# Reordering of the tensor engine's transposes, gate-logit products and shared-expert products in the first mixture front

A Trainium2 kernel in raw Bass, reviewed for correctness before it was run.

## The reference

~~~python
import numpy as np
import jax
import jax.numpy as jnp
def _softmax(x, axis=-1):
    return jax.nn.softmax(x, axis=axis)
def _gelu(x):
    return jax.nn.gelu(x, approximate=True)
def _silu(x):
    return jax.nn.silu(x)
def _sigmoid(x):
    return jax.nn.sigmoid(x)
def _layernorm(x, axis=-1, eps=1e-05):
    m = jnp.mean(x, axis=axis, keepdims=True)
    v = jnp.var(x, axis=axis, keepdims=True)
    return (x - m) / jnp.sqrt(v + eps)
def _scatter_add(tgt, idx, src, axis=0):
    return tgt.at[idx].add(src)
def _segment_sum(src, seg, n):
    return jax.ops.segment_sum(src, seg, n)
kernel_name = 'mk_seq_preln_d2_jaxref_r8_32ae03'
def setup_inputs(seed: int=0):
    np.random.seed(seed)
    _w = jnp.asarray
    def _L0_attn_setup():
        import jax, jax.numpy as jnp
        import numpy as np
        B, T, FEATS, HEAD = (2, 256, 256, 16)
        DIM_HEAD = FEATS // HEAD
        EPS = float(jnp.finfo(jnp.float32).eps)
        def _rms_norm(u, g):
            return u * jax.lax.rsqrt(jnp.mean(u * u, axis=-1, keepdims=True) + EPS) * g
        key = jax.random.key(seed)
        kx, kw = jax.random.split(key)
        x = jax.random.normal(kx, (B, T, FEATS), dtype=jnp.float32)
        W = jax.random.normal(kw, (FEATS, FEATS), dtype=jnp.float32) / np.sqrt(FEATS)
        g1 = jnp.ones((DIM_HEAD,), dtype=jnp.float32)
        g2 = jnp.ones((DIM_HEAD,), dtype=jnp.float32)
        g3 = jnp.ones((DIM_HEAD,), dtype=jnp.float32)
        return {'x': x, 'W': W, 'g1': g1, 'g2': g2, 'g3': g3}
    _L0_attn_in = _L0_attn_setup()
    def _L0_ffn_setup():
        import jax, jax.numpy as jnp
        import numpy as np
        B, S, D = (2, 512, 256)
        H = 512
        HS = H // 2
        E = 4
        TOPK = 2
        SCALE = 0.02
        def _swiglu(xt, wu, wg, wd):
            return jax.nn.silu(xt @ wu.T) * (xt @ wg.T) @ wd.T
        key = jax.random.key(seed)
        ks = jax.random.split(key, 8)
        return {'x': jax.random.normal(ks[0], (B, S, D), dtype=jnp.float32), 'gate_w': jax.random.normal(ks[1], (E, D), dtype=jnp.float32) * SCALE, 'w1': jax.random.normal(ks[2], (E, H, D), dtype=jnp.float32) * SCALE, 'w3': jax.random.normal(ks[3], (E, H, D), dtype=jnp.float32) * SCALE, 'w2': jax.random.normal(ks[4], (E, D, H), dtype=jnp.float32) * SCALE, 'sw1': jax.random.normal(ks[5], (HS, D), dtype=jnp.float32) * SCALE, 'sw3': jax.random.normal(ks[6], (HS, D), dtype=jnp.float32) * SCALE, 'sw2': jax.random.normal(ks[7], (D, HS), dtype=jnp.float32) * SCALE}
    _L0_ffn_in = _L0_ffn_setup()
    def _L1_attn_setup():
        import jax, jax.numpy as jnp
        import numpy as np
        B, T, D = (4, 512, 256)
        LAYER_ID, N_LAYERS = (0, 12)
        LN_EPS = 1e-05
        def _wkv(w, u, k, v):
            Bb, Tt, Dd = k.shape
            neg_ew = -jnp.exp(w)
            def step(carry, kv):
                aa, bb, pp = carry
                kt, vt = kv
                qt = jnp.maximum(pp, kt + u)
                e1 = jnp.exp(pp - qt)
                e2 = jnp.exp(kt + u - qt)
                out = (e1 * aa + e2 * vt) / (e1 * bb + e2)
                pp_new = jnp.maximum(pp + neg_ew, kt)
                f1 = jnp.exp(pp - pp_new)
                f2 = jnp.exp(kt - pp_new)
                return ((f1 * aa + f2 * vt, f1 * bb + f2, pp_new), out)
            init = (jnp.zeros((Bb, Dd), k.dtype), jnp.zeros((Bb, Dd), k.dtype), jnp.full((Bb, Dd), -1e+38, k.dtype))
            kT = jnp.swapaxes(k, 0, 1)
            vT = jnp.swapaxes(v, 0, 1)
            _, outT = jax.lax.scan(step, init, (kT, vT))
            return jnp.swapaxes(outT, 0, 1)
        key = jax.random.key(seed)
        ks = jax.random.split(key, 9)
        s = 0.02
        x = jax.random.normal(ks[0], (B, T, D), jnp.float32)
        Wk = jax.random.normal(ks[1], (D, D), jnp.float32) * s
        Wv = jax.random.normal(ks[2], (D, D), jnp.float32) * s
        Wr = jax.random.normal(ks[3], (D, D), jnp.float32) * s
        Wo = jax.random.normal(ks[4], (D, D), jnp.float32) * s
        tm_k = jax.random.uniform(ks[5], (1, 1, D), jnp.float32)
        tm_v = jax.random.uniform(ks[6], (1, 1, D), jnp.float32)
        tm_r = jax.random.uniform(ks[7], (1, 1, D), jnp.float32)
        ratio_0_to_1 = LAYER_ID / max(N_LAYERS - 1, 1)
        ratio_1_to_almost_0 = 1.0 - LAYER_ID / N_LAYERS
        i = jnp.arange(D, dtype=jnp.float32)
        time_decay = -5.0 + 8.0 * (i / (D - 1)) ** (0.7 + 1.3 * ratio_0_to_1)
        zigzag = (jnp.arange(D) % 3 - 1).astype(jnp.float32) * ratio_1_to_almost_0
        time_first = jnp.full((D,), jnp.log(jnp.float32(0.3))) + zigzag
        ln_g = jnp.ones((D,), jnp.float32)
        ln_b = jnp.zeros((D,), jnp.float32)
        return {'x': x, 'Wk': Wk, 'Wv': Wv, 'Wr': Wr, 'Wo': Wo, 'tm_k': tm_k, 'tm_v': tm_v, 'tm_r': tm_r, 'time_decay': time_decay, 'time_first': time_first, 'ln_g': ln_g, 'ln_b': ln_b}
    _L1_attn_in = _L1_attn_setup()
    def _L1_ffn_setup():
        import jax, jax.numpy as jnp
        import numpy as np
        NUM_EXPERTS = 8
        TOP_K = 2
        key = jax.random.key(seed)
        ks = jax.random.split(key, 7)
        B, S, H, I, E = (4, 256, 256, 256, NUM_EXPERTS)
        sc = 0.02
        return {'hidden_states': jax.random.normal(ks[0], (B, S, H), dtype=jnp.float32), 'gate_w': jax.random.normal(ks[1], (E, H), dtype=jnp.float32) * sc, 'gate_b': jax.random.normal(ks[2], (E,), dtype=jnp.float32) * sc, 'w1': jax.random.normal(ks[3], (E, 2 * I, H), dtype=jnp.float32) * sc, 'b1': jax.random.normal(ks[4], (E, 2 * I), dtype=jnp.float32) * sc, 'w2': jax.random.normal(ks[5], (E, H, I), dtype=jnp.float32) * sc, 'b2': jax.random.normal(ks[6], (E, H), dtype=jnp.float32) * sc}
    _L1_ffn_in = _L1_ffn_setup()
    _d = {'L0_attn_x': _L0_attn_in['x'], 'L0_attn_W': _L0_attn_in['W'], 'L0_attn_g1': _L0_attn_in['g1'], 'L0_attn_g2': _L0_attn_in['g2'], 'L0_attn_g3': _L0_attn_in['g3'], 'L0_ffn_gate_w': _L0_ffn_in['gate_w'], 'L0_ffn_w1': _L0_ffn_in['w1'], 'L0_ffn_w3': _L0_ffn_in['w3'], 'L0_ffn_w2': _L0_ffn_in['w2'], 'L0_ffn_sw1': _L0_ffn_in['sw1'], 'L0_ffn_sw3': _L0_ffn_in['sw3'], 'L0_ffn_sw2': _L0_ffn_in['sw2'], 'L1_attn_Wk': _L1_attn_in['Wk'], 'L1_attn_Wv': _L1_attn_in['Wv'], 'L1_attn_Wr': _L1_attn_in['Wr'], 'L1_attn_Wo': _L1_attn_in['Wo'], 'L1_attn_tm_k': _L1_attn_in['tm_k'], 'L1_attn_tm_v': _L1_attn_in['tm_v'], 'L1_attn_tm_r': _L1_attn_in['tm_r'], 'L1_attn_time_decay': _L1_attn_in['time_decay'], 'L1_attn_time_first': _L1_attn_in['time_first'], 'L1_attn_ln_g': _L1_attn_in['ln_g'], 'L1_attn_ln_b': _L1_attn_in['ln_b'], 'L1_ffn_gate_w': _L1_ffn_in['gate_w'], 'L1_ffn_gate_b': _L1_ffn_in['gate_b'], 'L1_ffn_w1': _L1_ffn_in['w1'], 'L1_ffn_b1': _L1_ffn_in['b1'], 'L1_ffn_w2': _L1_ffn_in['w2'], 'L1_ffn_b2': _L1_ffn_in['b2']}
    _x0 = _d['L0_attn_x']
    _d['L0_attn_x'] = jax.random.normal(jax.random.fold_in(jax.random.key(seed), 1), (8, 256, 256), dtype=_x0.dtype)
    del _x0
    return _d
def reference(L0_attn_x, L0_attn_W, L0_attn_g1, L0_attn_g2, L0_attn_g3, L0_ffn_gate_w, L0_ffn_w1, L0_ffn_w3, L0_ffn_w2, L0_ffn_sw1, L0_ffn_sw3, L0_ffn_sw2, L1_attn_Wk, L1_attn_Wv, L1_attn_Wr, L1_attn_Wo, L1_attn_tm_k, L1_attn_tm_v, L1_attn_tm_r, L1_attn_time_decay, L1_attn_time_first, L1_attn_ln_g, L1_attn_ln_b, L1_ffn_gate_w, L1_ffn_gate_b, L1_ffn_w1, L1_ffn_b1, L1_ffn_w2, L1_ffn_b2):
    def _L0_attn_ref(x, W, g1, g2, g3):
        import jax, jax.numpy as jnp
        import numpy as np
        B, T, FEATS, HEAD = (2, 256, 256, 16)
        DIM_HEAD = FEATS // HEAD
        EPS = float(jnp.finfo(jnp.float32).eps)
        def _rms_norm(u, g):
            return u * jax.lax.rsqrt(jnp.mean(u * u, axis=-1, keepdims=True) + EPS) * g
        Bb, Tt, C = x.shape
        sqrt_d = jnp.asarray(DIM_HEAD ** 0.5, dtype=x.dtype)
        w = (x @ W.T).reshape(Bb, Tt, HEAD, DIM_HEAD).transpose(0, 2, 1, 3)
        q = _rms_norm(w, g1)
        k = _rms_norm(w, g2)
        v = _rms_norm(w, g3)
        att = jnp.einsum('bhid,bhjd->bhij', q, k) / sqrt_d
        score = jax.nn.softmax(att, axis=-1) + jax.nn.softmax(att, axis=-2)
        y = jnp.einsum('bhij,bhjd->bihd', score, v).reshape(Bb, Tt, C)
        return y @ W
    def _L0_ffn_ref(x, gate_w, w1, w3, w2, sw1, sw3, sw2):
        import jax, jax.numpy as jnp
        import numpy as np
        B, S, D = (2, 512, 256)
        H = 512
        HS = H // 2
        E = 4
        TOPK = 2
        SCALE = 0.02
        def _swiglu(xt, wu, wg, wd):
            return jax.nn.silu(xt @ wu.T) * (xt @ wg.T) @ wd.T
        orig_shape = x.shape
        xt = x.reshape(-1, orig_shape[-1])
        T = xt.shape[0]
        logits = xt @ gate_w.T
        probs = jax.nn.softmax(logits, axis=-1)
        topk_weight, topk_idx = jax.lax.top_k(probs, TOPK)
        rows = jnp.arange(T)[:, None]
        combine = jnp.zeros((T, E), dtype=x.dtype).at[rows, topk_idx].add(topk_weight)
        y = jnp.zeros_like(xt)
        for e in range(E):
            y = y + combine[:, e:e + 1] * _swiglu(xt, w1[e], w3[e], w2[e])
        y = y + _swiglu(xt, sw1, sw3, sw2)
        return y.reshape(orig_shape)
    def _L1_attn_ref(x, Wk, Wv, Wr, Wo, tm_k, tm_v, tm_r, time_decay, time_first, ln_g, ln_b):
        import jax, jax.numpy as jnp
        import numpy as np
        B, T, D = (4, 512, 256)
        LAYER_ID, N_LAYERS = (0, 12)
        LN_EPS = 1e-05
        def _wkv(w, u, k, v):
            Bb, Tt, Dd = k.shape
            neg_ew = -jnp.exp(w)
            def step(carry, kv):
                aa, bb, pp = carry
                kt, vt = kv
                qt = jnp.maximum(pp, kt + u)
                e1 = jnp.exp(pp - qt)
                e2 = jnp.exp(kt + u - qt)
                out = (e1 * aa + e2 * vt) / (e1 * bb + e2)
                pp_new = jnp.maximum(pp + neg_ew, kt)
                f1 = jnp.exp(pp - pp_new)
                f2 = jnp.exp(kt - pp_new)
                return ((f1 * aa + f2 * vt, f1 * bb + f2, pp_new), out)
            init = (jnp.zeros((Bb, Dd), k.dtype), jnp.zeros((Bb, Dd), k.dtype), jnp.full((Bb, Dd), -1e+38, k.dtype))
            kT = jnp.swapaxes(k, 0, 1)
            vT = jnp.swapaxes(v, 0, 1)
            _, outT = jax.lax.scan(step, init, (kT, vT))
            return jnp.swapaxes(outT, 0, 1)
        xs = jnp.pad(x, ((0, 0), (1, 0), (0, 0)))[:, :-1, :]
        xk = x * tm_k + xs * (1.0 - tm_k)
        xv = x * tm_v + xs * (1.0 - tm_v)
        xr = x * tm_r + xs * (1.0 - tm_r)
        k = jnp.einsum('btd,ed->bte', xk, Wk)
        v = jnp.einsum('btd,ed->bte', xv, Wv)
        r = jax.nn.sigmoid(jnp.einsum('btd,ed->bte', xr, Wr))
        wkv = _wkv(time_decay, time_first, k, v)
        mu = jnp.mean(wkv, axis=-1, keepdims=True)
        var = jnp.mean(jnp.square(wkv - mu), axis=-1, keepdims=True)
        ln = (wkv - mu) * jax.lax.rsqrt(var + LN_EPS) * ln_g + ln_b
        rwkv = r * ln
        return jnp.einsum('btd,ed->bte', rwkv, Wo)
    def _L1_ffn_ref(hidden_states, gate_w, gate_b, w1, b1, w2, b2):
        import jax, jax.numpy as jnp
        import numpy as np
        NUM_EXPERTS = 8
        TOP_K = 2
        B, S, H = hidden_states.shape
        x = hidden_states.reshape(-1, H)
        logits = x @ gate_w.T + gate_b
        top_vals, top_idx = jax.lax.top_k(logits, TOP_K)
        routing = jax.nn.softmax(top_vals.astype(jnp.float32), axis=-1).astype(x.dtype)
        out = jnp.zeros_like(x)
        E = w1.shape[0]
        for e in range(E):
            h = x @ w1[e].T + b1[e]
            x_glu = h[:, 0::2]
            x_lin = h[:, 1::2]
            y = x_glu * jax.nn.sigmoid(1.702 * x_glu) * (x_lin + 1.0)
            ye = y @ w2[e].T + b2[e]
            we = jnp.sum(routing * (top_idx == e), axis=-1)
            out = out + ye * we[:, None]
        return out.reshape(B, S, H)
    x = L0_attn_x
    x = x + _L0_attn_ref(_layernorm(x, axis=-1), L0_attn_W, L0_attn_g1, L0_attn_g2, L0_attn_g3)
    x = x + _L0_ffn_ref(_layernorm(x, axis=-1), L0_ffn_gate_w, L0_ffn_w1, L0_ffn_w3, L0_ffn_w2, L0_ffn_sw1, L0_ffn_sw3, L0_ffn_sw2)
    x = x + _L1_attn_ref(_layernorm(x, axis=-1), L1_attn_Wk, L1_attn_Wv, L1_attn_Wr, L1_attn_Wo, L1_attn_tm_k, L1_attn_tm_v, L1_attn_tm_r, L1_attn_time_decay, L1_attn_time_first, L1_attn_ln_g, L1_attn_ln_b)
    x = x + _L1_ffn_ref(_layernorm(x, axis=-1), L1_ffn_gate_w, L1_ffn_gate_b, L1_ffn_w1, L1_ffn_b1, L1_ffn_w2, L1_ffn_b2)
    return x
_drawn_inputs = setup_inputs
def setup_inputs(seed=0):
    import zlib
    import numpy as np
    out = dict(_drawn_inputs(seed))
    spreads = {'L0_attn_g1': (1.0, 0.2),
     'L0_attn_g2': (1.0, 0.2),
     'L0_attn_g3': (1.0, 0.2),
     'L1_attn_ln_g': (1.0, 0.6),
     'L1_attn_ln_b': (0.0, 0.8)}
    factors = {'L0_ffn_gate_w': 8.0,
     'L0_ffn_w1': 8.0,
     'L0_ffn_w3': 8.0,
     'L0_ffn_w2': 8.0,
     'L0_ffn_sw1': 6.039,
     'L0_ffn_sw3': 5.949,
     'L0_ffn_sw2': 6.0,
     'L1_attn_Wk': 2.711,
     'L1_attn_Wr': 4.589,
     'L1_attn_tm_k': 8.0,
     'L1_attn_tm_v': 5.875,
     'L1_attn_tm_r': 8.0,
     'L1_attn_time_decay': 8.0,
     'L1_attn_time_first': 8.0,
     'L1_ffn_gate_w': 2.669,
     'L1_ffn_gate_b': 8.0,
     'L1_ffn_b1': 8.0,
     'L1_ffn_b2': 7.046}
    for name, (base, spread) in spreads.items():
        noise = np.random.default_rng([zlib.crc32(name.encode()), seed]).standard_normal(out[name].shape)
        drawn = base * np.exp(spread * noise) if base else spread * noise
        out[name] = jnp.asarray(drawn.astype(out[name].dtype))
    for name, factor in factors.items():
        out[name] = (out[name] * factor).astype(out[name].dtype)
    return out
~~~

## The kernel before

This version passed the check below.

Parts that the change does not touch are left out, as marked.

~~~python
from contextlib import ExitStack, contextmanager
import numpy as np
import concourse.bass as bass
from concourse import mybir
ALU = mybir.AluOpType
ACT = mybir.ActivationFunctionType
F32 = mybir.dt.float32
F32R = mybir.dt.float32r
AX_X = mybir.AxisListType.X
P = 128
B, T, D = 8, 256, 256
TOK = B * T
NT = TOK // P
KB = D // P
S = T // P
NH, DH = 16, 16
NP = NH // 2
LN_EPS = 1e-5
RMS_EPS = 1.1920928955078125e-07
def f32(ap):
    return ap.bitcast(F32)
def at_least(eng, semaphore, value):
# ... lines 23 to 33 left out
def shared_memory(nc, ctx):
    m = Names()
    sb = lambda name, shape, dt=F32: ctx.enter_context(nc.sbuf_tensor(name, shape, dt))
# ... lines 37 to 51 left out
    m.banks = ctx.enter_context(nc.psum_tensor("banks", [P, 8, 512], F32))
    return m
def attention_phase(nc, m, A, ctx, k, first_inputs):
    SMALL_BOUND = 60.0
    NQ, QH = 4, 4
    NB = QH * S
    SUMS_ON_DVE = NB - S
    I32 = mybir.dt.int32
    sb = lambda name, shape, dt=F32: ctx.enter_context(nc.sbuf_tensor(f"a_{name}", shape, dt))
    sem = lambda name: nc.alloc_semaphore(f"a_{name}")
# ... lines 62 to 642 left out
def mixture_memory(nc, v, ctx, side):
    k = Names()
    sb = lambda name, shape, dt=F32: ctx.enter_context(nc.sbuf_tensor(f"{v.tag}_{name}", shape, dt, side=side))
# ... lines 646 to 653 left out
    k.xn_dram = nc.dram_tensor(f"{v.tag}_xn", [TOK + 1, D], F32).ap()
    k.y_dram = nc.dram_tensor(f"{v.tag}_y", [2 * TOK + v.tiles * P, D], F32).ap()
    return k
def weight_part(nc, v, part, ctx, side):
    sb = lambda name, shape: ctx.enter_context(nc.sbuf_tensor(f"{v.tag}_{name}", shape, F32R, side=side))
    return ([sb(f"w13_{part}{kb}", [P, v.experts, 2 * v.hidden]) for kb in range(KB)],
            [sb(f"w2_{part}{hb}", [P, v.experts, D]) for hb in range(v.hb)])
def weight_units(v, k):
    AT_ONCE = 1024
# ... lines 663 to 675 left out
class Ranking:
    def __init__(self, nc, m, v, k, ctx):
        E, NTL = v.experts, v.tiles
        I32, F16 = mybir.dt.int32, mybir.dt.float16
        sb = lambda name, shape, dt=F32: ctx.enter_context(nc.sbuf_tensor(f"{v.tag}k_{name}", shape, dt))
        sem = lambda name: nc.alloc_semaphore(f"{v.tag}k_{name}")
# ... lines 682 to 695 left out
        self.passed, self.ef = sb("passed", [P, NTL, E]), sb("ef", [P, NTL])
        self.unused, self.neg_spare = sb("unused", [P, NTL]), sb("neg_spare", [P, NTL])
        (self.step, self.exponentials_done, self.picks, self.ranked, self.rows_ready, self.counted, self.named, self.planed,
         self.zeros_ready, self.tiles_known, self.first_plane, self.numbered) = (
            sem(n) for n in "step exponentials_done picks ranked rows_ready counted named planed "
            "zeros_ready tiles_known first_plane numbered".split())
        self.upto_psum, self.count_psum = m.banks[:, 0, 0:E * NT], m.banks[:, 1, 0:E * NT]
        self.named_psum, self.plane_psum = m.banks[:, 2, 0:NTL], m.banks[:, 0, 0:NTL]
    def clear(self, pool):
        pool.memset(self.zeros[:], 0.0).then_inc(self.zeros_ready, 1)
    def lay_out(self, act):
        act.activation(self.token[:], self.m.token[:], ACT.Copy).then_inc(self.numbered, 1)
        act.activation(self.numbers[:], self.m.count_up[:].unsqueeze(2).broadcast_to([P, P, 2 * NT]),
                       ACT.Copy).then_inc(self.numbered, 1)
    def exponentials(self, act):
        act.wait_ge(self.picks, 1)
        act.activation(self.ex[:], self.eq[:], ACT.Exp).then_inc(self.exponentials_done, 1)
        act.activation(self.ex2[:], self.diff[:], ACT.Exp).then_inc(self.exponentials_done, 1)
    def negate(self, act):
        act.wait_ge(self.tiles_known, 1)
        act.activation(self.tile_plane[:], self.tile_oh[:, :, 0:NT], ACT.Copy, scale=-1.0).then_inc(self.first_plane, 1)
    def count(self, pe):
        flat = self.both[:].rearrange("p e t -> p (e t)")
        pe.wait_ge(self.ranked, 1)
        pe.matmul(self.upto_psum, self.m.upper[:], flat, start=True, stop=True)
        pe.matmul(self.count_psum, self.m.ones[:], flat, start=True, stop=True).then_inc(self.counted, 1)
    def list(self, pe):
        pe.wait_ge(self.rows_ready, 1)
        for j in range(2 * NT):
            last = pe.matmul(self.named_psum, self.row_oh[:, :, j], self.tile_tok[:, :, j],
                             start=(j == 0), stop=(j == 2 * NT - 1))
        last.then_inc(self.named, 1)
        pe.wait_ge(self.first_plane, 1)
        for j in range(NT):
            last = pe.matmul(self.plane_psum, self.row_oh[:, :, j], self.tile_plane[:, :, j],
                             start=(j == 0), stop=(j == NT - 1))
        last.then_inc(self.planed, 1)
    def Steps(self, dve):
        return RankSteps(self, dve)
class RankSteps:
    def __init__(self, rank, dve):
        self.k, self.m, self.v, self.t, self.dve, self.done = rank.k, rank.m, rank.v, rank, dve, 0
        E = rank.v.experts
        self.e_last = lambda ap: ap.rearrange("p e t -> p t e")
        self.over_e = lambda ap: ap.unsqueeze(1).broadcast_to([P, E, NT])
        self.over_t = lambda ap: ap.unsqueeze(2).broadcast_to([P, E, NT])
        self.flat = lambda t: t[:].rearrange("p e t -> p (e t)")
    def then(self, ins):
        self.done += 1
        ins.then_inc(self.t.step, 1)
        self.dve.wait_ge(self.t.step, self.done)
    def choose(self, c):
        t, dve, then, over_e = self.t, self.dve, self.then, self.over_e
        source = (self.k.logits, t.lg2)[c]
        then(dve.tensor_reduce(t.mx[:, c, :], self.e_last(source[:]), AX_X, ALU.max))
        then(dve.tensor_tensor(t.eq[:], source[:], over_e(t.mx[:, c, :]), ALU.is_equal))
        then(dve.tensor_tensor(t.eq[:], t.eq[:], self.over_t(self.m.expert_less[self.v.tag][:]), ALU.mult))
        then(dve.tensor_reduce(t.imin[:], self.e_last(t.eq[:]), AX_X, ALU.min))
        then(dve.tensor_tensor(t.oh[:, c], t.eq[:], over_e(t.imin[:]), ALU.is_equal))
        if c == 0:
            then(dve.scalar_tensor_tensor(out=self.flat(t.lg2), in0=t.oh[:, 0].rearrange("p e t -> p (e t)"), scalar=-3e38,
                                          in1=self.flat(self.k.logits), op0=ALU.mult, op1=ALU.add))
    def pair(self):
        t, dve = self.t, self.dve
        dve.tensor_tensor(t.both[:], t.oh[:, 0], t.oh[:, 1], ALU.add).then_inc(t.ranked, 1)
        dve.tensor_tensor(t.diff[:], t.mx[:, 1, :], t.mx[:, 0, :], ALU.subtract)
        dve.tensor_tensor(t.eq[:], self.k.logits[:], self.over_e(t.mx[:, 0, :]), ALU.subtract).then_inc(t.picks, 1)
    def place(self):
        t, dve, then, over_e, over_t, flat = self.t, self.dve, self.then, self.over_e, self.over_t, self.flat
        dve.wait_ge(t.counted, 1)
        dve.wait_ge(t.zeros_ready, 1)
        then(dve.tensor_copy(flat(t.count_of), t.count_psum))
        then(dve.tensor_tensor_scan(flat(t.upto_here), flat(t.count_of), t.zeros[:], 0.0, ALU.add, ALU.add))
        then(dve.tensor_tensor(t.before[:], t.upto_here[:], t.count_of[:], ALU.subtract))
        then(dve.tensor_tensor(t.ne[:], t.upto_here[:, :, NT - 1], t.before[:, :, 0], ALU.subtract))
        then(dve.tensor_tensor(t.full[:], over_t(t.ne[:]), over_e(self.m.group_starts[:]), ALU.is_gt))
        then(dve.tensor_reduce(t.groups_of[:], t.full[:], AX_X, ALU.add))
        then(dve.tensor_tensor_scan(t.group_end[:], t.groups_of[:], t.zeros[:, 0:self.v.experts], 0.0, ALU.add, ALU.add))
        then(dve.tensor_tensor(t.base[:], t.group_end[:], t.groups_of[:], ALU.subtract))
        then(dve.scalar_tensor_tensor(out=t.base[:], in0=t.base[:], scalar=float(P), in1=t.before[:, :, 0],
                                      op0=ALU.mult, op1=ALU.subtract))
    def positions(self):
        t, dve, then, flat = self.t, self.dve, self.then, self.flat
        then(dve.tensor_tensor(flat(t.rank), t.upto_psum, flat(t.before), ALU.add))
        then(dve.tensor_tensor(t.rank[:], t.rank[:], self.over_t(t.base[:]), ALU.add))
        for c in range(2):
            then(dve.tensor_tensor(t.picked[:], t.rank[:], t.oh[:, c], ALU.mult))
            then(dve.tensor_reduce(t.posf[:, c, :], self.e_last(t.picked[:]), AX_X, ALU.add))
        then(dve.tensor_copy(t.pos_i[:], t.posf[:]))
        pos = t.pos_i[:].rearrange("p c t -> p (c t)")
        dve.tensor_scalar(t.tile_i[:], pos, 7, None, ALU.arith_shift_right)
        then(dve.tensor_scalar(t.row_i[:], pos, P - 1, None, ALU.bitwise_and))
        dve.tensor_copy(t.tile_f[:], t.tile_i[:])
        then(dve.tensor_copy(t.row_f[:], t.row_i[:]))
    def tables(self):
        t, dve, NTL = self.t, self.dve, self.v.tiles
        wide = lambda ap, n: ap[:].unsqueeze(1).broadcast_to([P, n, 2 * NT])
        dve.wait_ge(t.numbered, 2)
        dve.tensor_tensor(t.tile_oh[:], wide(t.tile_f, NTL), t.numbers[:, 0:NTL, :], ALU.is_equal).then_inc(t.tiles_known, 1)
        dve.tensor_tensor(t.row_oh[:], wide(t.row_f, P), t.numbers[:], ALU.is_equal)
        dve.wait_ge(t.tiles_known, 1)
        dve.tensor_tensor(t.tile_tok[:], t.tile_oh[:], wide(t.token, NTL), ALU.mult).then_inc(t.rows_ready, 1)
    def experts(self):
        t, dve, then, E, NTL = self.t, self.dve, self.then, self.v.experts, self.v.tiles
        dve.tensor_scalar(t.neg_spare[:], self.m.count_up[:, 0:NTL], -float(P), self.m.neg_row[:, 0:1], ALU.mult, ALU.add)
        then(dve.tensor_tensor(t.passed[:], t.group_end[:].unsqueeze(1).broadcast_to([P, NTL, E]),
                               self.m.count_up[:, 0:NTL].unsqueeze(2).broadcast_to([P, NTL, E]), ALU.is_le))
        then(dve.tensor_reduce(t.ef[:], t.passed[:], AX_X, ALU.add))
        then(dve.tensor_scalar(t.ef[:], t.ef[:], float(E - 1), None, ALU.min))
        then(dve.tensor_copy(self.k.expert_of[:], t.ef[:]))
        self.k.experts_known = (t.step, self.done)
    def rows(self):
        t, dve, then, k = self.t, self.dve, self.then, self.k
        dve.wait_ge(t.named, 1)
        then(dve.tensor_scalar(k.token_of[:], t.named_psum, float(TOK), None, ALU.add))
        then(dve.scalar_tensor_tensor(out=t.unused[:], in0=t.named_psum, scalar=0.0, in1=t.neg_spare[:],
                                      op0=ALU.is_equal, op1=ALU.mult))
        dve.wait_ge(t.planed, 1)
        then(dve.scalar_tensor_tensor(out=t.unused[:], in0=t.plane_psum, scalar=float(TOK), in1=t.unused[:],
                                      op0=ALU.mult, op1=ALU.subtract))
        then(dve.scalar_tensor_tensor(out=k.slot_of[:], in0=t.unused[:], scalar=2.0 * TOK, in1=t.named_psum,
                                      op0=ALU.add, op1=ALU.add))
        k.rows_known = (t.step, self.done)
    def weigh(self):
        t, dve, then, weight = self.t, self.dve, self.then, self.k.weight
        dve.wait_ge(t.exponentials_done, 2)
        if self.v.gated == "all":
            then(dve.tensor_reduce(t.total[:], self.e_last(t.ex[:]), AX_X, ALU.add))
        else:
            then(dve.tensor_scalar(t.total[:], t.ex2[:], 1.0, None, ALU.add))
        then(dve.reciprocal(weight[:, 0, :], t.total[:]))
        then(dve.tensor_tensor(weight[:, 1, :], t.ex2[:], weight[:, 0, :], ALU.mult))
def first_front(nc, m, v, k, ctx, block):
    E, HS = v.experts, k.shared_hidden
    HSB = HS // P
    sb = lambda name, shape, dt=F32: ctx.enter_context(nc.sbuf_tensor(f"{v.tag}r_{name}", shape, dt))
    sem = lambda name: nc.alloc_semaphore(f"{v.tag}r_{name}")
    th, s1, h = (sb(n, [P, 2, HSB * S * P]) for n in ("th", "s1", "h"))
    xt = sb("xt", [P, B, KB, S * P])
    xn, spare = sb("xn", [P, NT, D]), sb("spare", [1, D])
    (xn_ready, xt_in, xt_ready, logits_in, logits_ready, spare_zero, up_done, th_done, s1_done, h_done, down_done, added) = (
        sem(n) for n in "xn_ready xt_in xt_ready logits_in logits_ready spare_zero up_done th_done s1_done h_done "
        "down_done added".split())
    k.stored, k.hi_done, k.lo_done = (sem(n) for n in "stored hi_done lo_done".split())
    k.all_stored = 16 * (B + 1)
    rank = Ranking(nc, m, v, k, ctx)
    parts, take_low = weight_units(v, k)
    k.later_parts = ()
    glu = lambda c: m.banks[:, 3 + 2 * (c % 2), :]
    lin = lambda c: m.banks[:, 4 + 2 * (c % 2), :]
    result = m.banks[:, 7, :]
    @block.sync
    def _(sp):
        sp.wait_ge(spare_zero, 1)
        sp.dma_start(k.xn_dram[TOK:TOK + 1], spare[:]).then_inc(k.stored, 16)
        for b in range(B):
            sp.wait_ge(xn_ready, b + 1)
            sp.dma_start(k.xn_dram[S * P * b:S * P * (b + 1)].rearrange("(s p) d -> p s d", p=P),
                         xn[:, S * b:S * b + S, :]).then_inc(k.stored, 16)
    @block.gpsimd
    def _(pool):
        pool.memset(spare[:], 0.0).then_inc(spare_zero, 1)
        rank.clear(pool)
    @block.tensor
    def _(pe):
        def turn(b):
            pe.wait_ge(xn_ready, b + 1)
            at_least(pe, xt_ready, b - 1)
            for kb in range(KB):
                for s in range(S):
                    last = pe.transpose(m.banks[:, b % 2, (kb * S + s) * P:(kb * S + s + 1) * P],
                                        xn[:, S * b + s, kb * P:(kb + 1) * P], m.ident[:])
            last.then_inc(xt_in, 1)
        def gates(b):
            pe.wait_ge(xt_ready, b + 1)
            for s in range(S):
                at = (S * b + s) * E
                for kb in range(KB):
                    last = pe.matmul(m.banks[:, 2, at:at + E], xt[:, b, kb, s * P:(s + 1) * P], k.gate[:, kb, :],
                                     start=(kb == 0), stop=(kb == KB - 1))
            last.then_inc(logits_in, 1)
        def up(c):
            at_least(pe, h_done, c - 1)
            for j, bank in enumerate((glu(c), lin(c))):
                for hb in range(HSB):
                    col = j * HS + hb * P
                    for kb in range(KB):
                        last = pe.matmul(bank[:, hb * S * P:(hb + 1) * S * P], k.s13[:, kb, col:col + P], xt[:, c, kb, :],
                                         start=(kb == 0), stop=(kb == KB - 1))
            last.then_inc(up_done, 1)
        def down(c):
            pe.wait_ge(h_done, c + 1)
            at_least(pe, added, c)
            for s in range(S):
                for hb in range(HSB):
                    last = pe.matmul(result[:, s * D:(s + 1) * D], h[:, c % 2, hb * S * P + s * P:hb * S * P + (s + 1) * P],
                                     k.s2[:, hb, :], start=(hb == 0), stop=(hb == HSB - 1))
            last.then_inc(down_done, 1)
        turn(0)
        turn(1)
        gates(0)
        up(0)
        for c in range(3):
            for b in (2 * c + 2, 2 * c + 3):
                turn(b)
                gates(b - 1)
            up(c + 1)
            if c == 2:
                gates(B - 1)
            down(c)
        for c in range(3, B - 1):
            up(c + 1)
            if c == 3:
                rank.count(pe)
            elif c == 5:
                rank.list(pe)
            down(c)
        down(B - 1)
    @block.scalar
    def _(act):
        def take_x(b):
            act.wait_ge(xt_in, b + 1)
            act.activation(xt[:, b].rearrange("p k t -> p (k t)"), m.banks[:, b % 2, :], ACT.Copy).then_inc(xt_ready, 1)
        def take_high(n):
            hi, lo = parts[n]
            act.activation(hi, f32(lo), ACT.Copy).then_inc(k.hi_done, 1)
        def tanh(c):
            act.wait_ge(up_done, c + 1)
            at_least(act, s1_done, c - 1)
            act.activation(th[:, c % 2], glu(c), ACT.Tanh, scale=v.slope / 2).then_inc(th_done, 1)
        act.preload_act_table(ACT.Exp)
        take_x(0)
        take_high(0)
        take_x(1)
        take_high(1)
        tanh(0)
        for n in (2, 3):
            take_x(n)
            take_high(n)
        take_high(4)
        tanh(1)
        take_high(5)
        take_x(4)
        take_high(6)
        take_x(5)
        take_high(7)
        take_high(8)
        tanh(2)
        take_high(9)
        take_x(6)
        take_high(10)
        take_x(7)
        rank.lay_out(act)
        tanh(3)
        rank.exponentials(act)
        take_high(11)
        tanh(4)
        rank.negate(act)
        for c in range(5, B):
            tanh(c)
    @block.vector
    def _(dve):
        def norm(b):
            for t in range(S * b, S * b + S):
                last = dve.tensor_scalar(xn[:, t, :], m.x_res[:, t, :], m.mv[:, t, 0:1], m.rstd[:, t:t + 1],
                                         ALU.subtract, ALU.mult)
            last.then_inc(xn_ready, 1)
        def gated(c):
            dve.wait_ge(th_done, c + 1)
            dve.scalar_tensor_tensor(out=s1[:, c % 2], in0=th[:, c % 2], scalar=1.0, in1=glu(c), op0=ALU.add,
                                     op1=ALU.mult).then_inc(s1_done, 1)
            dve.wait_ge(s1_done, c + 1)
            at_least(dve, down_done, c - 1)
            dve.scalar_tensor_tensor(out=h[:, c % 2], in0=s1[:, c % 2], scalar=0.5, in1=lin(c), op0=ALU.mult,
                                     op1=ALU.mult).then_inc(h_done, 1)
        def add(c):
            two = m.x_res[:, S * c:S * c + S, :]
            dve.wait_ge(down_done, c + 1)
            dve.tensor_tensor(two, two, result.rearrange("p (s c) -> p s c", s=S), ALU.add).then_inc(added, 1)
        for b in range(B):
            norm(b)
        take_low(dve, 0)
        gated(0)
        for n in range(1, 5):
            take_low(dve, n)
        gated(1)
        add(0)
        for n in range(5, 8):
            take_low(dve, n)
        gated(2)
        add(1)
        for n in range(8, 10):
            take_low(dve, n)
        dve.wait_ge(logits_in, B)
        dve.tensor_copy(k.logits[:], m.banks[:, 2, 0:NT * E].rearrange("p (t e) -> p e t", e=E)).then_inc(logits_ready, 1)
        dve.wait_ge(logits_ready, 1)
        steps = rank.Steps(dve)
        steps.choose(0)
        steps.choose(1)
        steps.pair()
        gated(3)
        add(2)
        steps.place()
        steps.positions()
        gated(4)
        add(3)
        steps.tables()
        gated(5)
        add(4)
        steps.experts()
        steps.rows()
        take_low(dve, 10)
        gated(6)
        add(5)
        steps.weigh()
        take_low(dve, 11)
        gated(7)
        add(6)
        add(7)
def second_front(nc, m, v, k, ctx, block):
    E = v.experts
    sb = lambda name, shape, dt=F32: ctx.enter_context(nc.sbuf_tensor(f"{v.tag}r_{name}", shape, dt))
    sem = lambda name: nc.alloc_semaphore(f"{v.tag}r_{name}")
    xn, xt, spare = sb("xn", [P, NT, D]), sb("xt", [P, 2, KB, S * P]), sb("spare", [1, D])
    xn_ready, xt_in, xt_ready, logits_in, logits_ready, spare_zero = (
        sem(n) for n in "xn_ready xt_in xt_ready logits_in logits_ready spare_zero".split())
    k.stored, k.hi_done, k.lo_done = (sem(n) for n in "stored hi_done lo_done".split())
    k.all_stored = 16 * (B + 1)
    rank = Ranking(nc, m, v, k, ctx)
    parts, take_low = weight_units(v, k)
    FIRST_NORMS, LATER_PARTS = 5, 3
    k.later_parts = range(len(parts) - LATER_PARTS, len(parts))
    @block.sync
    def _(sp):
        sp.wait_ge(spare_zero, 1)
        sp.dma_start(k.xn_dram[TOK:TOK + 1], spare[:]).then_inc(k.stored, 16)
        for b in range(B):
            sp.wait_ge(xn_ready, b + 1)
            sp.dma_start(k.xn_dram[S * P * b:S * P * (b + 1)].rearrange("(s p) d -> p s d", p=P),
                         xn[:, S * b:S * b + S, :]).then_inc(k.stored, 16)
    @block.gpsimd
    def _(pool):
        pool.memset(spare[:], 0.0).then_inc(spare_zero, 1)
        rank.clear(pool)
    @block.tensor
    def _(pe):
        def turn(b):
            pe.wait_ge(xn_ready, b + 1)
            at_least(pe, xt_ready, b - 1)
            for kb in range(KB):
                for s in range(S):
                    last = pe.transpose(m.banks[:, b % 2, (kb * S + s) * P:(kb * S + s + 1) * P],
                                        xn[:, S * b + s, kb * P:(kb + 1) * P], m.ident[:])
            last.then_inc(xt_in, 1)
        def gates(b):
            pe.wait_ge(xt_ready, b + 1)
            for s in range(S):
                at = (S * b + s) * E
                for kb in range(KB):
                    last = pe.matmul(m.banks[:, 2, at:at + E], xt[:, b % 2, kb, s * P:(s + 1) * P], k.gate[:, kb, :],
                                     start=(kb == 0), stop=(kb == KB - 1))
            last.then_inc(logits_in, 1)
        turn(0)
        for b in range(B):
            if b + 1 < B:
                turn(b + 1)
            gates(b)
        rank.count(pe)
        rank.list(pe)
    @block.scalar
    def _(act):
        def take_high(n):
            hi, lo = parts[n]
            act.activation(hi, f32(lo), ACT.Copy).then_inc(k.hi_done, 1)
        act.preload_act_table(ACT.Exp)
        for b in range(B):
            act.wait_ge(xt_in, b + 1)
            at_least(act, logits_in, b - 1)
            act.activation(xt[:, b % 2].rearrange("p k t -> p (k t)"), m.banks[:, b % 2, :], ACT.Copy).then_inc(xt_ready, 1)
            take_high(b)
        for n in range(B, len(parts)):
            take_high(n)
        rank.lay_out(act)
        rank.exponentials(act)
        rank.negate(act)
    @block.vector
    def _(dve):
        def norm(b):
            for t in range(S * b, S * b + S):
                last = dve.tensor_scalar(xn[:, t, :], m.x_res[:, t, :], m.mv[:, t, 0:1], m.rstd[:, t:t + 1],
                                         ALU.subtract, ALU.mult)
            last.then_inc(xn_ready, 1)
        for b in range(FIRST_NORMS):
            norm(b)
        for n in range(len(parts) - LATER_PARTS):
            take_low(dve, n)
            if n + FIRST_NORMS < B:
                norm(n + FIRST_NORMS)
        dve.wait_ge(logits_in, B)
        dve.tensor_tensor(k.logits[:], m.banks[:, 2, 0:NT * E].rearrange("p (t e) -> p e t", e=E),
                          k.gate_b[:].unsqueeze(2).broadcast_to([P, E, NT]), ALU.add).then_inc(logits_ready, 1)
        dve.wait_ge(logits_ready, 1)
        steps = rank.Steps(dve)
        steps.choose(0)
        steps.choose(1)
        steps.pair()
        steps.place()
        steps.positions()
        steps.tables()
# ... lines 1105 to 1107 left out
def expert_phase(nc, m, v, k, ctx, block, A, r):
    HB, NTL, HID = v.hb, v.tiles, v.hidden
    GB, YB, SCATTER_LAG = 6, 8, 3
    sb = lambda name, shape, dt=F32: ctx.enter_context(nc.sbuf_tensor(f"{v.tag}x_{name}", shape, dt))
    sem = lambda name: nc.alloc_semaphore(f"{v.tag}x_{name}")
# ... lines 1113 to 1126 left out
    PREPARE_FROM = 4
    U = 2 * HID // 512
# ... lines 1129 to 1340 left out
def planes_phase(nc, m, v, k, out, ctx, block):
    sb = lambda name, shape, dt=F32: ctx.enter_context(nc.sbuf_tensor(f"{v.tag}c_{name}", shape, dt))
    sem = lambda name: nc.alloc_semaphore(f"{v.tag}c_{name}")
# ... lines 1344 to 1376 left out
def rwkv_memory(nc, ctx):
    EB = KB
    r = Names()
    sb = lambda name, shape, dt=F32: ctx.enter_context(nc.sbuf_tensor("r_" + name, shape, dt))
# ... lines 1381 to 1387 left out
def rwkv_phase(nc, m, r, k, ctx, block, A, v, later):
    EB = KB
    NEVER = -1e38
    YB = 4
    sb = lambda name, shape, dt=F32: ctx.enter_context(nc.sbuf_tensor("r_" + name, shape, dt))
    sem = lambda name: nc.alloc_semaphore("r_" + name)
# ... lines 1394 to 1417 left out
    def schedule(w):
        def front(b):
            w.turn(b)
            w.take_x(b)
        w.weigh(0)
# ... lines 1423 to 1479 left out
    class Work:
# ... lines 1481 to 1484 left out
        def norm(self, b): pass
        def turn(self, b): pass
        def take_x(self, b): pass
        def products(self, b): pass
# ... lines 1489 to 1532 left out
    def _(pe):
        class PE(Work):
            def turn(self, b):
                pe.wait_ge(done["xn_ready"], b + 1)
                at_least(pe, done["xt_ready"], b)
# ... lines 1538 to 1812 left out
def first_weights(nc, v, k, ctx):
    sb = lambda name, shape: ctx.enter_context(nc.sbuf_tensor(f"{v.tag}_{name}", shape, F32, side="right"))
# ... lines 1815 to 1841 left out
def laid_out(inputs):
# ... lines 1843 to 1845 left out
    a = {
# ... lines 1847 to 1849 left out
        "L0_attn_g_cols": np.stack([np.tile(i[f"L0_attn_g{n}"], P // DH) for n in (1, 2, 3)], axis=1),
# ... lines 1851 to 1864 left out
def kernel(**inputs):
# ... lines 1866 to 1869 left out
    A = {name[3:]: nc.dram_tensor(name, a.shape, mybir.dt.from_np(a.dtype), kind="ExternalInput").ap()
         for name, a in arrays.items()}
    out = nc.dram_tensor("out_x", (TOK, D), F32, kind="ExternalOutput").ap()
# ... lines 1873 to 1876 left out
~~~

## The change

The tensor engine's program in `first_front` is rearranged so that the shared expert's first product `up(0)` is issued right after the first two transposes and the gate products come later. In each of the three trips, `gates(b)` now precedes `turn(b + 2)`, with the last two gate products after `up(3)`. The aim is to start the tanh and gating chain on the other engines sooner and to fill the wait for transposed blocks with the small gate matmuls. No arithmetic, buffer or semaphore is added or removed.

~~~diff
--- before.py
+++ after.py
@@ -892,16 +892,16 @@
                                      k.s2[:, hb, :], start=(hb == 0), stop=(hb == HSB - 1))
             last.then_inc(down_done, 1)
         turn(0)
         turn(1)
-        gates(0)
         up(0)
         for c in range(3):
-            for b in (2 * c + 2, 2 * c + 3):
-                turn(b)
-                gates(b - 1)
+            for b in (2 * c, 2 * c + 1):
+                gates(b)
+                turn(b + 2)
             up(c + 1)
             if c == 2:
+                gates(B - 2)
                 gates(B - 1)
             down(c)
         for c in range(3, B - 1):
             up(c + 1)
~~~

## The check

The check is the build for the chip, then a run in the instruction-level simulator with its race detector on. The run must end, and the outputs must be finite and agree with the reference within bounds. The ways it can end:

A. it passes
B. a data race: two accesses to the same memory (SBUF, PSUM or DRAM) that nothing orders, a PSUM bank conflict among them
C. a semaphore race: a wait that different increments can meet, or an increment or clear that is not ordered with a wait and can change what the wait sees
D. deadlock or hang: instructions wait on each other for ever, whether the build finds the cycle, the simulator stops, or the run times out
E. NaN or inf turns up in an output or on the way
F. wrong values: finite, but they differ from the reference by more than the check allows
G. a read of memory that was never written or still holds another tile's data, or an access out of bounds
H. the build refuses the kernel: no space, an operand or instruction that the hardware rules do not allow, or a check of the builder such as low-precision accumulation
I. the chip stops the program with an error

## The review, before the run

**New tensor-engine order.** turn 0, turn 1, up 0 | gates 0, turn 2, gates 1, turn 3, up 1, down 0 | gates 2, turn 4, gates 3, turn 5, up 2, down 1 | gates 4, turn 6, gates 5, turn 7, up 3, gates 6, gates 7, down 2 | up 4, and so on unchanged.

**`xt`, the riskiest buffer.** ScalarE writes `xt[:, b]` in `take_x(b)` and increments `xt_ready`. `gates(b)` and `up(b)` read it.
- `gates` has its own guard, `pe.wait_ge(xt_ready, b + 1)`.
- `up` has none. Its only wait is `at_least(pe, h_done, c - 1)`, which protects the glu and lin banks. It has relied on earlier waits in the tensor engine's stream.

Highest `xt_ready` value waited for before each `up(c)`, which needs c + 1:
- up 1: `gates(1)` waited for 2. Safe.
- up 2: `gates(3)` waited for 4. Safe.
- up 3: `gates(5)` and `turn(7)` waited for 6. Safe.
- up 4 to up 7: `gates(7)` waited for 8. Safe.
- up 0: it needs 1. Before it stand `turn(0)` with `at_least(pe, xt_ready, -1)` and `turn(1)` with `at_least(pe, xt_ready, 0)`. Neither can hold anything back, and `up(0)` itself asks for `h_done` at least -1.

The other waits before `up(0)` are for `xn_ready` 1 and 2. Those come from VectorE's `norm` and say nothing about ScalarE. In the old order `gates(0)` stood before `up(0)` and supplied `xt_ready >= 1`.

So `up(0)` reads `xt[:, 0, kb, :]` as moving operand while `take_x(0)` may still be writing it, or has not begun. `take_x(0)` starts only after `turn(0)` increments `xt_in`. It copies 512 fp32 columns, about 186 + 0.833 × 512 ≈ 610 ns by the Trainium skill's ScalarE page, possibly behind `preload_act_table`. Against that, the tensor engine has only `turn(1)`'s four 128-column transposes to do. An overlap is likely, and no semaphore path excludes it whatever the timing. The Trainium skill's big-picture page says that engines synchronise only through semaphores.

**How it would show.** The race detector should report the ScalarE write of `xt[:, 0]` against the tensor-engine read. If the read comes wholly first, the bytes are unwritten or left from an earlier phase, so an uninitialised-read report or NaN is the alternative.

**Transpose banks 0 and 1.** `turn(b)` reuses bank `b % 2` after `at_least(pe, xt_ready, b - 1)`, which means `take_x(b-2)` has finished. Safe.

**Glu and lin banks 3 to 6.** `up(c)` reuses a pair after `h_done >= c - 1`, when both gating reads of c-2 are done. Tanh reads glu before them. Safe.

**Bank 2, logits.** Each two-matmul group closes before the next opens, and `start` clears bits, not data. VectorE reads after `logits_in` 8. Eight `gates` calls remain, 0 to 7, one each. Safe.

**Result bank 7 and `h`.** The `h_done`, `added` and `down_done` waits are unchanged. Safe.

**Deadlock.**
- `tanh(0)` needs `up(0)`, which waits for nothing late.
- `take_x(2)` and `take_x(3)` follow `tanh(0)` and need turns 2 and 3, whose waits are `xt_ready` 1 and 2.
- `take_x(4)` and `take_x(5)` follow `tanh(1)` and need turns 4 and 5, with waits 3 and 4.
- `take_x(6)` and `take_x(7)` follow `tanh(2)`; turns 6 and 7 wait for 5 and 6.
- `gates(6)` and `gates(7)` need `xt_ready` 7 and 8, both issued before `tanh(3)`.
- VectorE's `logits_in` wait follows `gated(2)` and `add(1)`, which need only up 2 and down 1.

There is no cycle.

**Semaphores.** Every semaphore keeps one incrementing engine and the same totals.

**Shapes and numerics.** Operands are untouched. Nothing new for the build to refuse.

**Least trust:** `up(0)` placed directly after `turn(1)`.

A 3%, B 81%, C 1%, D 1%, E 5%, F 2%, G 6%, H 0.5%, I 0.5%

Forecast: B.

## The result

The version failed with a data race.

~~~text
RaceCondition: Single-core race (core 0)
WRITE(f0r_xt) without proper synchronization with prior op READ(f0r_xt) which is PE instruction #815, but this WRITE is only synchronized with PE instructions through #804.
Prior Instruction I-5688 :  PE Matmult out=[dt.float32@banks_set+2304:[[4096, 128], [1, 256]]] in=[dt.float32@f0r_xt_set:[[4096, 128], [1, 256]], dt.float32@f0_s13_set+384:[[1024, 128], [1, 128]]] start_tensor_calc=True stop_tensor_calc=False tile_size=(128, 128) tile_position=(0, 0) 
Current Instruction I-5932 : ACT Activation wait:S[f0r_xt_in]>=1 out=[dt.float32@f0r_xt_set:[[4096, 128], [1, 512]]] in=[dt.float32@banks_set:[[4096, 128], [1, 512]], 0, 1, 0] func=ActivationFunctionType.Copy  update:S[f0r_xt_ready]++1
~~~

## The repair

A later version passed the same check. Against the failing version:

~~~diff
--- before.py
+++ after.py
@@ -869,18 +869,19 @@
         def gates(b):
             pe.wait_ge(xt_ready, b + 1)
             for s in range(S):
                 at = (S * b + s) * E
                 for kb in range(KB):
                     last = pe.matmul(m.banks[:, 2, at:at + E], xt[:, b, kb, s * P:(s + 1) * P], k.gate[:, kb, :],
                                      start=(kb == 0), stop=(kb == KB - 1))
             last.then_inc(logits_in, 1)
         def up(c):
+            pe.wait_ge(xt_ready, c + 1)
             at_least(pe, h_done, c - 1)
             for j, bank in enumerate((glu(c), lin(c))):
                 for hb in range(HSB):
                     col = j * HS + hb * P
                     for kb in range(KB):
                         last = pe.matmul(bank[:, hb * S * P:(hb + 1) * S * P], k.s13[:, kb, col:col + P], xt[:, c, kb, :],
                                          start=(kb == 0), stop=(kb == KB - 1))
             last.then_inc(up_done, 1)
         def down(c):
~~~

## Why

**The fault.** `up(c)` reads `xt[:, c, kb, :]`, but its only wait in the failing version is `at_least(pe, h_done, c - 1)`. That wait guards the reuse of the glu and lin banks and says nothing about `xt`.

Before the change, `gates(0)` stood ahead of `up(0)`. Its `pe.wait_ge(xt_ready, b + 1)` held the tensor engine until ScalarE's `take_x(0)` had filled `xt[:, 0]`. The change moved `gates(0)` behind `up(0)`, so `up(0)` lost an order it had never asked for itself.

Nothing else before `up(0)` supplies it. `turn(0)` and `turn(1)` call `at_least(pe, xt_ready, b - 1)` with -1 and 0. Their `xn_ready` waits concern VectorE's `norm`.

**Decoding the message.**
- The output is `banks_set+2304`, and 2304 = 4 × 512 + 256. That is bank 4, column 256: `lin(0)`, second half.
- The weights start at `f0_s13_set+384`. With `HS` = 256, `j * HS + hb * P` = 384 gives j = 1, hb = 1, and the start flag gives kb = 0.
- The input is `f0r_xt_set` at offset 0, the 256 columns of `xt[:, 0, 0, :]`.

So the read is the seventh of the eight matmuls of `up(0)`. The write is `take_x(0)`: it waits for `f0r_xt_in` >= 1 and writes 512 columns at offset 0.

The instruction numbers agree. `take_x(0)` knows of the tensor engine only what `xt_in` >= 1 tells, the last transpose of `turn(0)`. If that is #804, each transpose and matmul takes one number and the waits between them take none, `turn(1)`'s four transposes end at #808 and the seventh matmul of `up(0)` is #815. This numbering is inferred, but it fits exactly.

**Order of events.** The message calls the matmul the prior operation. In the checker's order that matmul's read of `xt[:, 0, 0, :]` therefore came before ScalarE's write. The checker reports this as a write not ordered after an earlier read. The intended dependency runs the other way: the read should follow the write.

**The repair.** The one added line is `pe.wait_ge(xt_ready, c + 1)` in `up`. For c = 0 it waits for 1, which only `take_x(0)` supplies. It restores the producer-to-consumer order, so it cures the fault and does more than quiet the check.

It cannot hang at c = 0. `take_x(0)` needs only `turn(0)`, which precedes `up(0)` on the tensor engine, and on ScalarE, within `first_front`, only the table preload precedes it.

For c = 1 to 7 the line is redundant in this order. `gates(1)`, `gates(3)` and `gates(5)` have already waited for 2, 4 and 6 before `up(1)`, `up(2)` and `up(3)`, and `gates(7)` has waited for 8 before `up(4)`.

The rest of the reordering stays in the repaired version, which passed. So the swap to `gates(b)` then `turn(b + 2)`, and the two gate products after `up(3)`, have nothing to do with the fault. Putting `gates(0)` back before `up(0)` in the new order should also work (not run).

**Not settled.** The evidence does not show what bytes `up(0)` read: memory never written, or data left at that address by an earlier phase. Nor does it show how far the output would have been off, since the run stopped at the race.

## On a chip

It could do harm: the tensor engine could multiply whatever `xt[:, 0]` held before `take_x(0)` finished, giving wrong shared-expert results for the first 256 tokens, depending on timing. This rests on the code, where no semaphore makes `up(0)` wait for `take_x(0)`, and on the Trainium skill's big-picture page, which says that engines run in parallel and synchronise only through semaphores. No chip run is shown.

## The review in hindsight

The forecast, B, and the named place were right. The deciding step was to list, before each `up(c)`, the highest `xt_ready` value the tensor engine had already waited for, and to compare it with c + 1. That table left `up(0)` alone with nothing, once `turn(0)` and `turn(1)` were seen to ask for -1 and 0. The review also saw that the old `gates(0)` had supplied the wait.

The timing is not settled. The review judged that "An overlap is likely" and kept an uninitialised-read report for the case where "the read comes wholly first". The message lists the matmul as the prior operation and the ScalarE copy as the later write, and the first report was a race, on the write and the read that the review had named. It does not show whether all of `up(0)`'s reads came first or how far the two overlapped in time. The review had said that no semaphore path orders the pair "whatever the timing". That alone was enough to expect a report, though not to choose between a race and an uninitialised read.

## What to carry to other kernels

When instructions on one engine are reordered, look for consumers with no wait of their own that relied on a wait made by an earlier instruction in that engine's stream. For each consumer, tabulate the highest value already waited for in the new order against the value it needs, first trip included. Placing the wait in the consumer itself, as the repair does in `up`, carries that one order along when instructions on its engine are moved; the producer's own order, the other buffers and deadlock must still be checked. A missing producer wait may be reported as an unordered write after a read, if the consumer ran first.
